# Shared-expert units: hidden product kept in SBUF, in the spent raw-weight buffer, instead of in place in the up PSUM bank

A Trainium2 kernel in raw Bass, reviewed for correctness before it was run.

## The reference

~~~python
import numpy as np
import jax
import jax.numpy as jnp
def _softmax(x, axis=-1):
    return jax.nn.softmax(x, axis=axis)
def _gelu(x):
    return jax.nn.gelu(x, approximate=True)
def _silu(x):
    return jax.nn.silu(x)
def _sigmoid(x):
    return jax.nn.sigmoid(x)
def _layernorm(x, axis=-1, eps=1e-05):
    m = jnp.mean(x, axis=axis, keepdims=True)
    v = jnp.var(x, axis=axis, keepdims=True)
    return (x - m) / jnp.sqrt(v + eps)
def _scatter_add(tgt, idx, src, axis=0):
    return tgt.at[idx].add(src)
def _segment_sum(src, seg, n):
    return jax.ops.segment_sum(src, seg, n)
kernel_name = 'mk_cond_resid_d4_seqx_r8_8c8696'
def setup_inputs(seed: int=0):
    np.random.seed(seed)
    _w = jnp.asarray
    def _rec_inputs():
        import jax
        import jax.numpy as jnp
        _rk = jax.random.key(seed)
        x = 7.22e-05 + 1 * jax.random.normal(jax.random.fold_in(_rk, 1), (8, 256, 128), jnp.float32)
        _lenS = 256 - jax.random.randint(jax.random.fold_in(_rk, 7), (8,), 0, max(1, 256 // 4) + 1, jnp.int32)
        _lenS2 = 256 - jax.random.randint(jax.random.fold_in(_rk, 8), (8,), 0, max(1, 256 // 4) + 1, jnp.int32)
        cond_8 = jax.random.uniform(jax.random.fold_in(_rk, 11), (8, 8), jnp.float32, 0.0, 0.999837)
        return (x, cond_8)
    x, cond_8 = _rec_inputs()
    def _L0_cond_setup():
        import jax, jax.numpy as jnp
        import numpy as np
        key = jax.random.key(seed)
        k1, k2, k3, k4, k5 = jax.random.split(key, 5)
        B, N, T, O, G = (32, 32, 128, 128, 8)
        x = jax.random.normal(k1, (B, N, T), dtype=jnp.float32)
        y = jax.random.uniform(k2, (B, G), dtype=jnp.float32)
        weight = jax.random.normal(k3, (G, O, T), dtype=jnp.float32) * (1.0 / np.sqrt(T))
        mask = jax.random.uniform(k4, (O, T), dtype=jnp.float32)
        bias = jax.random.normal(k5, (O,), dtype=jnp.float32)
        return {'x': x, 'y': y, 'weight': weight, 'mask': mask, 'bias': bias}
    _L0_cond_all = _L0_cond_setup()
    _L0_cond_in = {k: v for k, v in _L0_cond_all.items() if k in ('weight', 'mask', 'bias')}
    del _L0_cond_all
    def _L1_cond_setup():
        import jax, jax.numpy as jnp
        import numpy as np
        R = 16
        ALPHA = 32.0
        SCALING = ALPHA / R
        key = jax.random.key(seed)
        ks = jax.random.split(key, 6)
        B, T, C, O, E = (16, 1500, 128, 128, 8)
        x = jax.random.normal(ks[0], (B, T, C), dtype=jnp.float32)
        w = jax.random.uniform(ks[1], (B, E), dtype=jnp.float32)
        W_base = jax.random.normal(ks[2], (O, C), dtype=jnp.float32) * 0.02
        b_base = jax.random.normal(ks[3], (O,), dtype=jnp.float32) * 0.02
        As = jax.random.normal(ks[4], (E, R, C), dtype=jnp.float32) * 0.02
        Bs = jax.random.normal(ks[5], (E, O, R), dtype=jnp.float32) * 0.02
        return {'x': x, 'w': w, 'W_base': W_base, 'b_base': b_base, 'As': As, 'Bs': Bs}
    _L1_cond_all = _L1_cond_setup()
    _L1_cond_in = {k: v for k, v in _L1_cond_all.items() if k in ('W_base', 'b_base', 'As', 'Bs')}
    del _L1_cond_all
    def _L2_cond_setup():
        import jax, jax.numpy as jnp
        import numpy as np
        TOP_K = 2
        NUM_MOE_LAYERS = 12
        def _gemma_mlp(x, gate_w, up_w, down_w):
            g = jnp.einsum('bsh,hi->bsi', x, gate_w)
            u = jnp.einsum('bsh,hi->bsi', x, up_w)
            return jnp.einsum('bsi,ih->bsh', jax.nn.gelu(g, approximate=True) * u, down_w)
        key = jax.random.key(seed)
        ks = jax.random.split(key, 8)
        B, S, H, I, E = (32, 32, 128, 512, 8)
        std = 0.02
        return {'x': jax.random.normal(ks[0], (B, S, H), jnp.float32), 'router_logits': jax.random.normal(ks[1], (B, E), jnp.float32), 'skill_gate': jax.random.normal(ks[2], (E, H, I), jnp.float32) * std, 'skill_up': jax.random.normal(ks[3], (E, H, I), jnp.float32) * std, 'skill_down': jax.random.normal(ks[4], (E, I, H), jnp.float32) * std, 'shared_gate': jax.random.normal(ks[5], (H, I), jnp.float32) * std, 'shared_up': jax.random.normal(ks[6], (H, I), jnp.float32) * std, 'shared_down': jax.random.normal(ks[7], (I, H), jnp.float32) * std}
    _L2_cond_all = _L2_cond_setup()
    _L2_cond_in = {k: v for k, v in _L2_cond_all.items() if k in ('skill_gate', 'skill_up', 'skill_down', 'shared_gate', 'shared_up', 'shared_down')}
    del _L2_cond_all
    def _L3_cond_setup():
        import jax, jax.numpy as jnp
        import numpy as np
        B, S, D = (16, 256, 128)
        E, H = (8, 256)
        key = jax.random.key(seed)
        ks = jax.random.split(key, 8)
        scale = 0.02
        x = jax.random.normal(ks[0], (B, S, D), dtype=jnp.float32)
        opcode_onehot = jax.random.uniform(ks[1], (B, E), dtype=jnp.float32)
        W_up = jax.random.normal(ks[2], (E, H, D), dtype=jnp.float32) * scale
        b_up = jnp.zeros((E, H), dtype=jnp.float32)
        W_gate = jax.random.normal(ks[3], (E, H, D), dtype=jnp.float32) * scale
        b_gate = jnp.zeros((E, H), dtype=jnp.float32)
        W_down = jax.random.normal(ks[4], (E, D, H), dtype=jnp.float32) * scale
        b_down = jnp.zeros((E, D), dtype=jnp.float32)
        return {'x': x, 'opcode_onehot': opcode_onehot, 'W_up': W_up, 'b_up': b_up, 'W_gate': W_gate, 'b_gate': b_gate, 'W_down': W_down, 'b_down': b_down}
    _L3_cond_all = _L3_cond_setup()
    _L3_cond_in = {k: v for k, v in _L3_cond_all.items() if k in ('W_up', 'b_up', 'W_gate', 'b_gate', 'W_down', 'b_down')}
    del _L3_cond_all
    return {'x': x, 'cond_8': cond_8, 'L0_cond_weight': _L0_cond_in['weight'], 'L0_cond_mask': _L0_cond_in['mask'], 'L0_cond_bias': _L0_cond_in['bias'], 'L1_cond_W_base': _L1_cond_in['W_base'], 'L1_cond_b_base': _L1_cond_in['b_base'], 'L1_cond_As': _L1_cond_in['As'], 'L1_cond_Bs': _L1_cond_in['Bs'], 'L2_cond_skill_gate': _L2_cond_in['skill_gate'], 'L2_cond_skill_up': _L2_cond_in['skill_up'], 'L2_cond_skill_down': _L2_cond_in['skill_down'], 'L2_cond_shared_gate': _L2_cond_in['shared_gate'], 'L2_cond_shared_up': _L2_cond_in['shared_up'], 'L2_cond_shared_down': _L2_cond_in['shared_down'], 'L3_cond_W_up': _L3_cond_in['W_up'], 'L3_cond_b_up': _L3_cond_in['b_up'], 'L3_cond_W_gate': _L3_cond_in['W_gate'], 'L3_cond_b_gate': _L3_cond_in['b_gate'], 'L3_cond_W_down': _L3_cond_in['W_down'], 'L3_cond_b_down': _L3_cond_in['b_down']}
def reference(x, cond_8, L0_cond_weight, L0_cond_mask, L0_cond_bias, L1_cond_W_base, L1_cond_b_base, L1_cond_As, L1_cond_Bs, L2_cond_skill_gate, L2_cond_skill_up, L2_cond_skill_down, L2_cond_shared_gate, L2_cond_shared_up, L2_cond_shared_down, L3_cond_W_up, L3_cond_b_up, L3_cond_W_gate, L3_cond_b_gate, L3_cond_W_down, L3_cond_b_down):
    import jax
    import jax.numpy as jnp
    def _L0_cond_ref(x, y, weight, mask, bias):
        import jax, jax.numpy as jnp
        import numpy as np
        masked_w = weight * mask[None, :, :]
        w_bot = jnp.einsum('bg,got->bot', y, masked_w)
        return jnp.einsum('bnt,bot->bno', x, w_bot) + bias
    def _L1_cond_ref(x, w, W_base, b_base, As, Bs):
        import jax, jax.numpy as jnp
        import numpy as np
        R = 16
        ALPHA = 32.0
        SCALING = ALPHA / R
        out = jnp.einsum('btc,oc->bto', x, W_base) + b_base
        h = jnp.einsum('btc,erc->bter', x, As)
        lora = jnp.einsum('bter,eor,be->bto', h, Bs, w)
        return out + lora * SCALING
    def _L2_cond_ref(x, router_logits, skill_gate, skill_up, skill_down, shared_gate, shared_up, shared_down):
        import jax, jax.numpy as jnp
        import numpy as np
        TOP_K = 2
        NUM_MOE_LAYERS = 12
        def _gemma_mlp(x, gate_w, up_w, down_w):
            g = jnp.einsum('bsh,hi->bsi', x, gate_w)
            u = jnp.einsum('bsh,hi->bsi', x, up_w)
            return jnp.einsum('bsi,ih->bsh', jax.nn.gelu(g, approximate=True) * u, down_w)
        B = x.shape[0]
        E = skill_gate.shape[0]
        rw = jax.nn.softmax(router_logits.astype(jnp.float32), axis=-1)
        w, sel = jax.lax.top_k(rw, TOP_K)
        w = w / w.sum(axis=-1, keepdims=True)
        w = w.astype(x.dtype)
        scale = 1.0 / NUM_MOE_LAYERS
        w = scale * w + (1.0 - scale) * jax.lax.stop_gradient(w)
        dense_w = jnp.zeros((B, E), x.dtype).at[jnp.arange(B)[:, None], sel].add(w)
        def step(acc, params):
            g, u, d, we = params
            return (acc + we[:, None, None] * _gemma_mlp(x, g, u, d), None)
        out, _ = jax.lax.scan(step, jnp.zeros_like(x), (skill_gate, skill_up, skill_down, dense_w.T))
        out = out + _gemma_mlp(x, shared_gate, shared_up, shared_down)
        return out
    def _L3_cond_ref(x, opcode_onehot, W_up, b_up, W_gate, b_gate, W_down, b_down):
        import jax, jax.numpy as jnp
        import numpy as np
        B, S, D = (16, 256, 128)
        E, H = (8, 256)
        expert = jnp.argmax(opcode_onehot, axis=-1)
        wu, bu = (W_up[expert], b_up[expert])
        wg, bg = (W_gate[expert], b_gate[expert])
        wd, bd = (W_down[expert], b_down[expert])
        up = jnp.einsum('bsd,bhd->bsh', x, wu) + bu[:, None, :]
        gate = jnp.einsum('bsd,bhd->bsh', x, wg) + bg[:, None, :]
        hidden = jax.nn.silu(up) * gate
        out = jnp.einsum('bsh,bdh->bsd', hidden, wd) + bd[:, None, :]
        return out
    x = x + _L0_cond_ref(x, cond_8, L0_cond_weight, L0_cond_mask, L0_cond_bias)
    x = x + _L1_cond_ref(x, cond_8, L1_cond_W_base, L1_cond_b_base, L1_cond_As, L1_cond_Bs)
    x = x + _L2_cond_ref(x, cond_8, L2_cond_skill_gate, L2_cond_skill_up, L2_cond_skill_down, L2_cond_shared_gate, L2_cond_shared_up, L2_cond_shared_down)
    x = x + _L3_cond_ref(x, cond_8, L3_cond_W_up, L3_cond_b_up, L3_cond_W_gate, L3_cond_b_gate, L3_cond_W_down, L3_cond_b_down)
    return x
_drawn_inputs = setup_inputs
def setup_inputs(seed=0):
    import zlib
    import numpy as np
    out = dict(_drawn_inputs(seed))
    spreads = {'L3_cond_b_up': (0.0, 0.8), 'L3_cond_b_gate': (0.0, 0.8), 'L3_cond_b_down': (0.0, 0.322)}
    factors = {'L1_cond_b_base': 4.871,
     'L2_cond_skill_gate': 3.502,
     'L2_cond_skill_up': 3.439,
     'L2_cond_skill_down': 3.378,
     'L3_cond_W_up': 3.686,
     'L3_cond_W_gate': 3.691,
     'L3_cond_W_down': 3.583,
     'L2_cond_shared_gate': 2.737,
     'L2_cond_shared_down': 2.678}
    for name, (base, spread) in spreads.items():
        noise = np.random.default_rng([zlib.crc32(name.encode()), seed]).standard_normal(out[name].shape)
        drawn = base * np.exp(spread * noise) if base else spread * noise
        out[name] = jnp.asarray(drawn.astype(out[name].dtype))
    for name, factor in factors.items():
        out[name] = (out[name] * factor).astype(out[name].dtype)
    return out
~~~

## The kernel before

This version passed the check below.

Parts that the change does not touch are left out, as marked.

~~~python
from contextlib import ExitStack
import numpy as np
import concourse.bass as bass
from concourse import mybir
F32 = mybir.dt.float32
F32R = mybir.dt.float32r
I32 = mybir.dt.int32
ALU = mybir.AluOpType
ACT = mybir.ActivationFunctionType
AX_X = mybir.AxisListType.X
P = 128
B, S, D = 8, 256, 128
E = 8
RANK = 16
LORA_SCALE = 32.0 / RANK
I_MOE = 512
H_L3 = 256
TOKENS = B * S
PAIR = 2 * S
PAIRS = B // 2
SLAB = 3 * 256
SLAB_GU = 512
WIDE = 2 * SLAB_GU + 256
RAW_AT = SLAB_GU
DOWN_AT = 2 * SLAB_GU
HALVES = I_MOE // 256
SLABS_EXPERTS = E * HALVES
SLABS_L3 = E
MOE_LAYER_SCALE = 1.0 / 12
TBLK = D // RANK
UNITS_SHARED = PAIRS * 4
UNITS_ROUTED = B * 4
PREPS = UNITS_ROUTED + B
R0 = UNITS_SHARED
T0 = UNITS_SHARED + UNITS_ROUTED
W_SLOTS = 4
H_SLOTS = 4
DOWN_LAG = 3
ACC_AT = 2
ACC_BIAS = 2
WARM_UP = (256, 256, 128)
HI_UNIT = {2: 0, 3: 1, 5: 2, 6: 3, 8: 4, 9: 5, 10: 6, 11: 7}
# ... lines 43 to 45 left out
BIAS_POOL_Q = 1
BIAS_DVE_Q = 8
POOL_SUMS = (0, 1, 2, 4)
FINISHED = (3, 5, 6, 7)
DMA = 16
C_COND = 0
C_ROW = C_COND + B * E
C_DIAG = C_ROW + B
C_RANK = C_DIAG + B * RANK
C_VECS = C_RANK + E
C_W = C_VECS + 2 + 5 * E
C_COLS = C_W + 2 * P
def build(nc, x_first, first_in, second_in, third_in, fourth_in, x_rest, slabs_moe, slabs_l3, slabs_shared, outT):
    with ExitStack() as ctx:
        def sb(name, shape, dt=F32):
            return ctx.enter_context(nc.sbuf_tensor(name, shape, dt))
        def bank(name):
            return ctx.enter_context(nc.psum_tensor(name, [P, 512], F32))
        def sem(name):
            return ctx.enter_context(nc.semaphore(name))
        slabs = sb("slabs", [P, SLABS_EXPERTS + SLABS_L3, WIDE])
        sh_raw = sb("sh_raw", [P, HALVES * SLAB])
        scratch = slabs[:, SLABS_EXPERTS + 3:, :].rearrange("p s w -> p (s w)")
        taken = [0]
        def early(*shape):
# ... lines 71 to 73 left out
            part = scratch[:, at:at + n]
            return part if len(shape) == 1 else part.rearrange("p (a b) -> p a b", b=shape[1])
        x_res = sb("x_res", [P, TOKENS])
        cond_all = sb("cond_all", [P, C_COLS])
# ... lines 78 to 109 left out
        one_hot = sb("one_hot", [P, B, E])
        rest = sb("rest", [P, B, E])
        shift_pick = sb("shift_pick", [P, 2, B])
        exp_pick = sb("exp_pick", [P, 2, B])
        w_pick = sb("w_pick", [P, 2, B])
        w_sum = sb("w_sum", [P, B])
        w_norm = sb("w_norm", [P, 2, B])
        w_part = sb("w_part", [P, 2, B])
        w_rest = sb("w_rest", [P, 2, B])
        w_route = sb("w_route", [P, 2 * B])
        slab_at = sb("slab_at", [1, PREPS], I32)
        bias_prod = sb("bias_prod", [P, 5, B, E])
        bias_b = sb("bias_b", [P, 5, B])
        sh_hi = sb("sh_hi", [P, HALVES * SLAB], F32R)
        sh_lo = sb("sh_lo", [P, HALVES * SLAB], F32R)
        w_gu = sb("w_gu", [P, W_SLOTS, 2 * SLAB_GU], F32R)
        dn_hi = sb("dn_hi", [P, W_SLOTS, 256], F32R)
        dn_lo = sb("dn_lo", [P, W_SLOTS, 256], F32R)
        h_act = sb("h_act", [P, 2, 512])
        h_pair = sb("h_pair", [P, H_SLOTS, 2, 512], F32R)
        h_hi, h_lo = h_pair[:, :, 0, :], h_pair[:, :, 1, :]
        out_part = sb("out_part", [P, 2, S])
        table_first = sb("table_first", [P, 2])
        gate_ps = [bank("gate0"), bank("gate1")]
        up_ps = [bank("up0"), bank("up1"), bank("up2"), bank("up3")]
        acc_ps = ctx.enter_context(nc.psum_tensor("acc", [P, 2 * 512], F32))
        l3_up = [up_ps[0], up_ps[1], up_ps[3]]
        last_gate = [gate_ps[1][:, 0:S], gate_ps[0][:, 0:S]]
        last_up = [up_ps[1][:, 0:S], acc_ps[:, 512 + S:1024]]
        m_first_banks = [up_ps[0][:, 0:P], gate_ps[0][:, 0:P]]
        m_banks = [None, gate_ps[1][:, 0:S], up_ps[1][:, 0:S], acc_ps[:, S:2 * S]]
        d_first, d_second, d_third, d_fourth, d_x, d_x_rest = (
            sem(n) for n in ("d_first", "d_second", "d_third", "d_fourth", "d_x", "d_x_rest"))
        d_expert = [sem(f"d_expert{e}") for e in range(E)]
        d_l3 = [sem(f"d_l3_{k}") for k in range(E // 2)]
        d_gu = [sem(f"d_gu{k}") for k in range(W_SLOTS)]
        moe_hi, moe_lo = sem("moe_hi"), sem("moe_lo")
        l3_hi, l3_lo = sem("l3_hi"), sem("l3_lo")
        d_shared = [sem("d_shared0"), sem("d_shared1")]
        d_out, half_added = sem("d_out"), sem("half_added")
        dve_step, zeros_ready = sem("dve_step"), sem("zeros_ready")
        scaled_ready, bias_prod_ready = sem("scaled_ready"), sem("bias_prod_ready")
        bw_ready, base_ready = sem("bw_ready"), sem("base_ready")
        pool_step = sem("pool_step")
        top1_ready, top2_ready, second_ready, hit_ready, key_ready, first_ready = (
            sem(n) for n in ("top1_ready", "top2_ready", "second_ready", "hit_ready", "key_ready", "first_ready"))
        sum_ready, total_ready, scale_ready, route_ready = (
            sem(n) for n in ("sum_ready", "total_ready", "scale_ready", "route_ready"))
        w0_sum, lora_sum = sem("w0_sum"), sem("lora_sum")
        w0_ready, r1_ready = sem("w0_ready"), sem("r1_ready")
        m_sum, m_ready = sem("m_sum"), sem("m_ready")
        r1_first, m_first_sum, m_first = sem("r1_first"), sem("m_first_sum"), sem("m_first")
        a_bias_sum, a_bias_ready, c_sum = sem("a_bias_sum"), sem("a_bias_ready"), sem("c_sum")
        x2_first_sum, x2_sum, x2_ready, x2_hi_half, x2_hi, x2_lo = (
            sem(n) for n in ("x2_first_sum", "x2_sum", "x2_ready", "x2_hi_half", "x2_hi", "x2_lo"))
        shift_ready, exp_ready, table_ready = sem("shift_ready"), sem("exp_ready"), sem("table_ready")
        sh_hi_ready, sh_lo_ready = sem("sh_hi_ready"), sem("sh_lo_ready")
        gate_ready, up_ready = sem("gate_ready"), sem("up_ready")
        act_done, prod_done = sem("act_done"), sem("prod_done")
        h_hi_done, h_lo_done = sem("h_hi_done"), sem("h_lo_done")
        down_done = sem("down_done")
        acc_read = sem("acc_read")
        wd_hi_done, wd_lo_done = sem("wd_hi_done"), sem("wd_lo_done")
        biased, summed, finished = sem("biased"), sem("summed"), sem("finished")
        x3_hi, x3_lo = sem("x3_hi"), sem("x3_lo")
        block = ctx.enter_context(nc.Block())
        def acc(group, n):
            return acc_ps[:, bass.ds((group % 2) * 512, n)]
        def l3_acc(t):
            return (acc(0, S), acc(1, S), up_ps[2][:, 0:S], acc(0, S), up_ps[3][:, 0:S], gate_ps[1][:, 0:S],
                    gate_ps[0][:, 0:S], up_ps[0][:, 0:S])[t]
        def slab_of(engine, q):
            return engine.value_load(slab_at[0:1, bass.ds(q, 1)], min_val=0,
                                     max_val=(SLABS_EXPERTS + SLABS_L3 - 1) * WIDE)
        def slab_cols(at, offset, n):
            return slabs_flat[:, bass.ds(at + offset, n)]
        def hi_part(first, n):
            return slabs[:, first:first + n, 0:SLAB_GU]
        def raw_part(first, n):
            return slabs[:, first:first + n, RAW_AT:RAW_AT + SLAB_GU]
        def x2_ps(b):
            if b < 2:
                return up_ps[2 + b][:, 0:S]
            return acc_ps[:, 512 + (b % 2) * S:512 + (b % 2 + 1) * S]
        def h_of(u):
            return up_ps[u % 4][:] if u < T0 else l3_up[(u - T0) % 3][:]
        def rows(ap, b):
            return ap.unsqueeze(1).to_broadcast([P, b, ap.shape[-1]])
        slabs_flat = slabs[:].rearrange("p s w -> p (s w)")
        @block.sync
        def _(sp):
            sp.dma_start(cond_all[:, :], first_in).then_inc(d_first, DMA)
            sp.dma_start(second_sb[:, :, :], second_in).then_inc(d_second, DMA)
            sp.dma_start(third_sb[:, :, :], third_in).then_inc(d_third, DMA)
            sp.dma_start(fourth_sb[:, :, :], fourth_in).then_inc(d_fourth, DMA)
            sp.dma_start(x_res[:, 0:PAIR], x_first).then_inc(d_x, DMA)
            sp.dma_start(sh_raw[:, 0:SLAB], slabs_shared[0]).then_inc(d_shared[0], DMA)
            sp.dma_start(sh_raw[:, SLAB:], slabs_shared[1]).then_inc(d_shared[1], DMA)
            sp.dma_start(x_res[:, PAIR:], x_rest).then_inc(d_x_rest, DMA)
            for e in range(E):
                sp.dma_start(slabs[:, 2 * e:2 * e + 2, RAW_AT:], slabs_moe[:, 2 * e:2 * e + 2, :]).then_inc(d_expert[e], DMA)
            for k in range(E // 2):
                if k == 1:
                    sp.wait_ge(x2_sum, PAIRS - 1)
                first = SLABS_EXPERTS + 2 * k
                sp.dma_start(slabs[:, first:first + 2, RAW_AT:], slabs_l3[:, 2 * k:2 * k + 2, :]).then_inc(d_l3[k], DMA)
            sp.wait_ge(table_ready, 1)
            sp.wait_ge(moe_lo, E)
            for q in range(PREPS):
                if q == UNITS_ROUTED:
                    sp.wait_ge(l3_lo, E // 2)
                if q >= W_SLOTS:
                    sp.wait_ge(up_ready, R0 + q - W_SLOTS + 1)
                at = slab_of(sp, q)
                sp.dma_start(w_gu[:, q % W_SLOTS, :].bitcast(F32),
                             slab_cols(at, 0, 2 * SLAB_GU)).then_inc(d_gu[q % W_SLOTS], DMA)
            for t in (0, 1, 2, 3, 5, 6, 7):
                if t in POOL_SUMS:
                    sp.wait_ge(summed, POOL_SUMS.index(t) + 1)
                else:
                    sp.wait_ge(finished, FINISHED.index(t) + 1)
                at = slice(t * S, (t + 1) * S)
                sp.dma_start(outT[:, at], x_res[:, at]).then_inc(d_out, DMA)
            sp.wait_ge(d_out, B * DMA)
        @block.tensor
        def _(pe):
            def mm(out, lhsT, rhs, start, stop):
                return nc.tensor.matmul(out, lhsT, rhs, start=start, stop=stop)
            def split_product(out, a_hi, a_lo, b_hi, b_lo, start=True, stop=True):
                mm(out, a_hi, b_hi, start, False)
                mm(out, a_hi, b_lo, False, False)
                return mm(out, a_lo, b_hi, False, stop)
            pe.wait_ge(zeros_ready, 1)
            for n in WARM_UP:
                mm(acc_ps[:, 0:n], zeros[:], zeros[:, 0:1].to_broadcast([P, n]), True, True)
            for k in range(TBLK):
                if k == 0:
                    pe.wait_ge(d_first, DMA)
                elif k == 2:
                    pe.wait_ge(d_second, DMA)
                elif k == 6:
                    pe.wait_ge(d_third, DMA)
                block_sum = mm(up_ps[2 + k // 4][:, (k % 4) * P:(k % 4 + 1) * P], w_l0_blocks[k], y_diag, True, True)
                if k % 4 == 3:
                    block_sum.then_inc(w0_sum, 1)
            def lora(out, first_b, n):
                mm(out, lora_a, lora_bw[:, first_b:first_b + n, :].rearrange("p b o -> p (b o)"),
                   True, True).then_inc(lora_sum, 1)
            pe.wait_ge(bw_ready, 1)
            lora(gate_ps[0][:, 0:S], 0, 2)
            pe.wait_ge(d_fourth, DMA)
            mm(acc_ps[:, 512:512 + B], lora_aT, bias_l0.to_broadcast([P, B]), True, True).then_inc(a_bias_sum, 1)
            pe.wait_ge(bw_ready, 2)
            lora(gate_ps[1][:], 2, 4)
            def first_matrix():
                pe.wait_ge(w0_ready, 2)
                for b in range(2):
                    pe.wait_ge(r1_first, b + 1)
                    mm(m_first_banks[b], w0_b[:, b, :], r1_b[:, b, :], True, True).then_inc(m_first_sum, 1)
            def matrix(p):
                pe.wait_ge(r1_ready, 2)
                pe.wait_ge(w0_ready, 4)
                if p == 3:
                    pe.wait_ge(acc_read, ACC_BIAS)
                for b in (2 * p, 2 * p + 1):
                    at = (b % 2) * P
                    last = mm(m_banks[p][:, at:at + P], w0_b[:, b, :], r1_b[:, b, :], True, True)
                last.then_inc(m_sum, 1)
            first_matrix()
            pe.wait_ge(bw_ready, 3)
            lora(up_ps[1][:, 0:S], 6, 2)
            pe.wait_ge(base_ready, 1)
            pe.wait_ge(a_bias_ready, 1)
# ... lines 283 to 306 left out
            def up_free(u):
                if u in (2, 3):
                    pe.wait_ge(x2_ready, 1)
                    pe.wait_ge(x2_lo, 1)
                elif u >= T0:
                    pe.wait_ge(h_lo_done, (T0 - 3, T0 - 2, T0)[u - T0] if u < T0 + 3 else u - 2)
                elif u >= 4:
                    pe.wait_ge(h_lo_done, u - 3)
            def up_bank(u):
                return up_ps[u % 4] if u < T0 else l3_up[(u - T0) % 3]
            def shared_up(p, c):
                u = 4 * p + c
# ... lines 319 to 321 left out
                tok = bass.ds(p * PAIR, PAIR)
                for out, off, done in ((gate_ps[c % 2], 0, gate_ready), (up_ps[c], 256, up_ready)):
                    w = slice(at + off, at + off + P)
                    split_product(out[:], sh_hi[:, w], sh_lo[:, w], x_hi[:, tok], x_lo[:, tok]).then_inc(done, 1)
            def first_shared_up():
                pe.wait_ge(x2_hi_half, 1)
                pe.wait_ge(x2_hi, 1)
                parts = ((gate_ps[0], slice(0, P), gate_ready), (up_ps[0], slice(256, 256 + P), up_ready))
                for out, w, _ in parts:
                    mm(out[:], sh_hi[:, w], x_hi[:, 0:PAIR], True, False)
                pe.wait_ge(sh_lo_ready, 1)
                for out, w, _ in parts:
                    mm(out[:], sh_lo[:, w], x_hi[:, 0:PAIR], False, False)
# ... lines 335 to 337 left out
            def hidden_split(u):
                pe.wait_ge(h_hi_done, u + 1)
                pe.wait_ge(h_lo_done, u + 1)
            def acc_bank_free(group):
                pe.wait_ge(acc_read, group + 1)
# ... lines 343 to 358 left out
            def gate_up_split(q, off):
                slot = q % W_SLOTS
                return (w_gu[:, slot, off:off + P], w_gu[:, slot, SLAB_GU + off:SLAB_GU + off + P])
            def slab_up(u, q, b):
                gate_free(u)
# ... lines 364 to 382 left out
            def routed_down(q):
# ... lines 384 to 390 left out
                def both(c, start, stop):
                    w, h = slice(c * P, (c + 1) * P), slice(c * S, (c + 1) * S)
                    return mm(acc(b, 512), dn_hi[:, q % W_SLOTS, w], h_pair[:, slot, :, h], start, stop)
                def low(c):
                    w, h = slice(c * P, (c + 1) * P), slice(c * S, (c + 1) * S)
# ... lines 396 to 406 left out
            x2(X2_AFTER_UNIT[0])
            for u in range(1, UNITS_SHARED):
                p, c = u // 4, u % 4
                if p == 0:
                    pe.wait_ge(sh_hi_ready, c // 2 + 1)
                    pe.wait_ge(sh_lo_ready, c // 2 + 1)
                    pe.wait_ge(m_ready, 2)
                if c == 0:
# ... lines 415 to 427 left out
            def l3_down(t):
                if t < 2:
                    acc_bank_free(PAIRS + B + t)
                elif t == 2:
                    pe.wait_ge(h_lo_done, T0 - 1)
                elif t == 3:
                    pe.wait_ge(biased, 1)
                elif t == 4:
                    pe.wait_ge(h_lo_done, T0 + 6)
                else:
                    pe.wait_ge(act_done, T0 + 2 * (B - 1) + t - 4)
# ... lines 439 to 453 left out
            def last_down():
# ... lines 455 to 457 left out
                for c in range(2):
                    pe.wait_ge(h_hi_done, T0 + t + 1 + c)
                    pe.wait_ge(h_lo_done, T0 + t + 1 + c)
                    w = slice(c * P, (c + 1) * P)
                    h = slice(c * S, (c + 1) * S)
# ... lines 463 to 480 left out
        def _(act):
# ... lines 482 to 489 left out
            def round_shared(k):
                act.wait_ge(d_shared[k], DMA)
                at = slice(k * SLAB, (k + 1) * SLAB)
                nc.scalar.activation(sh_hi[:, at], sh_raw[:, at], ACT.Copy).then_inc(sh_hi_ready, 1)
            def round_x2(p):
                act.wait_ge(x2_sum, p)
# ... lines 496 to 507 left out
            def gelu(u):
                act.wait_ge(gate_ready, u + 1)
                if u >= 2:
                    act.wait_ge(prod_done, u - 1)
                nc.scalar.activation(h_act[:, u % 2, :], gate_ps[u % 2][:], ACT.Gelu_apprx_tanh).then_inc(act_done, 1)
            def round_h(u):
                act.wait_ge(prod_done, u + 1)
                if u >= H_SLOTS:
                    act.wait_ge(down_done, u + 1 - H_SLOTS)
                nc.scalar.activation(h_hi[:, u % H_SLOTS, :], h_of(u), ACT.Copy).then_inc(h_hi_done, 1)
            def round_expert(e):
                act.wait_ge(d_expert[e], DMA)
# ... lines 520 to 530 left out
            gelu(0)
            for u in range(1, UNITS_SHARED):
                if u - 1 in X2_AFTER_UNIT:
                    round_x2(X2_AFTER_UNIT[u - 1])
# ... lines 535 to 552 left out
            for t in range(B - 1):
# ... lines 554 to 558 left out
                for c in range(2):
                    nc.scalar.activation(h_act[:, t % 2, c * S:(c + 1) * S],
                                         gate_ps[t % 2][:, c * S:(c + 1) * S], ACT.Silu,
                                         bias=bias_b[:, c, t:t + 1]).then_inc(act_done, 1)
# ... lines 563 to 567 left out
            for c in range(2):
                act.wait_ge(gate_ready, u + 1 + c)
                nc.scalar.activation(h_act[:, t % 2, c * S:(c + 1) * S], last_gate[c], ACT.Silu,
                                     bias=bias_b[:, c, t:t + 1]).then_inc(act_done, 1)
                if c == 0:
# ... lines 573 to 583 left out
        def _(pool):
            steps = [0]
            def then(ins):
                steps[0] += 1
                ins.then_inc(pool_step, 1)
                pool.wait_ge(pool_step, steps[0])
            def over_e(ap):
                return ap.unsqueeze(2).to_broadcast([P, B, E])
            def lo_shared(k):
                at = slice(k * SLAB, (k + 1) * SLAB)
                pool.wait_ge(d_shared[k], DMA)
                pool.wait_ge(sh_hi_ready, k + 1)
                nc.gpsimd.tensor_tensor(sh_lo[:, at], sh_raw[:, at],
                                        sh_hi[:, at].bitcast(F32), ALU.subtract).then_inc(sh_lo_ready, 1)
            pool.wait_ge(top1_ready, 1)
            nc.gpsimd.tensor_tensor(shifted[:], cond_sb, over_e(top1[:]), ALU.subtract).then_inc(shift_ready, 1)
            pool.wait_ge(d_fourth, DMA)
            nc.gpsimd.tensor_tensor(base_i[:], ident, w_baseT, ALU.add).then_inc(base_ready, 1)
            pool.wait_ge(hit_ready, 1)
            nc.gpsimd.tensor_tensor(key[:], hit[:, 1], rows(rank_e, B), ALU.mult).then_inc(key_ready, 1)
            lo_shared(0)
            pool.wait_ge(first_ready, 1)
            table = slab_at[0:1, 0:UNITS_ROUTED].rearrange("p (b k h) -> p k b h", k=2, h=HALVES)
            for k in range(2):
                for h in range(HALVES):
                    nc.gpsimd.tensor_scalar(table[:, k, :, h], first[0:1, k], -float(HALVES * WIDE),
                                            float((E * HALVES + h) * WIDE), ALU.mult, ALU.add)
            nc.gpsimd.tensor_scalar(slab_at[0:1, UNITS_ROUTED:], first[0:1, 0], -float(WIDE),
                                    float((SLABS_EXPERTS + E) * WIDE), ALU.mult, ALU.add).then_inc(table_ready, 1)
            lo_shared(1)
            pool.wait_ge(second_ready, 1)
            pool.wait_ge(sum_ready, 1)
            then(nc.gpsimd.tensor_tensor(w_pick[:], exp_pick[:], rows(exp_sum[:], 2), ALU.mult))
            nc.gpsimd.tensor_tensor(w_sum[:], w_pick[:, 0], w_pick[:, 1], ALU.add).then_inc(total_ready, 1)
            pool.wait_ge(scale_ready, 1)
            then(nc.gpsimd.tensor_tensor(w_norm[:], w_pick[:], rows(w_sum[:], 2), ALU.mult))
            nc.gpsimd.tensor_scalar(w_part[:], w_norm[:], 1.0 - MOE_LAYER_SCALE, None, ALU.mult)
            then(nc.gpsimd.tensor_scalar(w_rest[:], w_norm[:], MOE_LAYER_SCALE, None, ALU.mult))
            nc.gpsimd.tensor_tensor(w_route[:].rearrange("p (b k) -> p k b", k=2), w_rest[:], w_part[:],
                                    ALU.add).then_inc(route_ready, 1)
# ... lines 624 to 643 left out
            for q in range(UNITS_ROUTED):
                lo_down(q)
                if q == BIAS_POOL_Q:
                    for k in range(5):
                        nc.gpsimd.tensor_tensor(bias_prod[:, k], rows(bias_l3[:, k], B), one_hot[:],
                                                ALU.mult).then_inc(bias_prod_ready, 1)
                if q in LO_L3_Q:
                    lo_l3(LO_L3_Q[q])
# ... lines 652 to 666 left out
        def _(dve):
            V = nc.vector
            steps = [0]
            def then(ins):
                steps[0] += 1
                ins.then_inc(dve_step, 1)
                dve.wait_ge(dve_step, steps[0])
            def over_e(ap):
                return ap.unsqueeze(2).to_broadcast([P, B, E])
            def choose_biases():
                then(V.tensor_reduce(bias_b[:], bias_prod[:], AX_X, ALU.add))
            V.memset(zeros[:], 0.0).then_inc(zeros_ready, 1)
            V.memset(shift_pick[:, 0], 0.0).then_inc(zeros_ready, 1)
            dve.wait_ge(d_first, DMA)
            V.tensor_scalar(cond_scaled[:], cond_row, LORA_SCALE, None, ALU.mult).then_inc(scaled_ready, 1)
            V.tensor_reduce(top1[:], cond_sb, AX_X, ALU.max).then_inc(top1_ready, 1)
            dve.wait_ge(top1_ready, 1)
            then(V.tensor_tensor(hit[:, 0], cond_sb, over_e(top1[:]), ALU.is_equal))
            then(V.tensor_tensor(key[:], hit[:, 0], rows(rank_e, B), ALU.mult))
            then(V.tensor_reduce(first[:, 0], key[:], AX_X, ALU.max))
            then(V.tensor_tensor(one_hot[:], rows(rank_e, B), over_e(first[:, 0]), ALU.is_equal))
            dve.wait_ge(d_third, DMA)
            def mask_w0(k, first_b, n):
                dve.wait_ge(w0_sum, k + 1)
                kk = slice(4 * k, 4 * k + 4)
                V.tensor_tensor(
                    w0_b[:].rearrange("o b (k t) -> o k b t", t=RANK)[:, kk, first_b:first_b + n],
                    up_ps[2 + k][:].rearrange("o (k b t) -> o k b t", k=4, t=RANK)[:, :, first_b:first_b + n],
                    mask.rearrange("o (k t) -> o k t", t=RANK)[:, kk].unsqueeze(2).to_broadcast([P, 4, n, RANK]),
                    ALU.mult).then_inc(w0_ready, 1)
            mask_w0(0, 0, 2)
            dve.wait_ge(shift_ready, 1)
            then(V.scalar_tensor_tensor(rest[:], one_hot[:], -3.0e38, shifted[:], ALU.mult, ALU.add))
            V.tensor_reduce(shift_pick[:, 1], rest[:], AX_X, ALU.max).then_inc(top2_ready, 1)
            dve.wait_ge(top2_ready, 1)
            V.tensor_tensor(hit[:, 1], rest[:], over_e(shift_pick[:, 1]), ALU.is_equal).then_inc(hit_ready, 1)
            mask_w0(1, 0, 2)
            dve.wait_ge(base_ready, 1)
            def add_base(k, first_b, n, bank):
                dve.wait_ge(lora_sum, k + 1)
                V.tensor_tensor(r1_b[:, first_b:first_b + n, :], bank.rearrange("c (b o) -> c b o", b=n),
                                rows(base_i[:], n), ALU.add).then_inc(r1_ready, 1)
            def combine(k):
                dve.wait_ge(m_sum, k)
                bb = slice(2 * k, 2 * k + 2)
                V.tensor_tensor(m_b[:, bb, :], m_banks[k].rearrange("c (b o) -> c b o", b=2),
                                r1_b[:, bb, :], ALU.add).then_inc(m_ready, 1)
            dve.wait_ge(lora_sum, 1)
            for b in range(2):
                V.tensor_tensor(r1_b[:, b, :], gate_ps[0][:, b * P:(b + 1) * P], base_i[:], ALU.add).then_inc(r1_first, 1)
            dve.wait_ge(a_bias_sum, 1)
            V.tensor_tensor(a_bias_y[:], acc_ps[:, 512:512 + B], cond_scaled[:], ALU.mult).then_inc(a_bias_ready, 1)
            mask_w0(0, 2, 6)
            dve.wait_ge(r1_first, 2)
            for b in range(2):
                dve.wait_ge(m_first_sum, b + 1)
                V.tensor_tensor(m_b[:, b, :], m_first_banks[b], r1_b[:, b, :], ALU.add).then_inc(m_first, 1)
            mask_w0(1, 2, 6)
            add_base(1, 2, 4, gate_ps[1][:])
            dve.wait_ge(c_sum, 1)
            V.tensor_scalar(c_b[:], acc_ps[:, 0:B], bias_l1, None, ALU.add).then_inc(acc_read, ACC_BIAS)
            add_base(2, 6, 2, up_ps[1][:, 0:S])
            dve.wait_ge(key_ready, 1)
            V.tensor_reduce(first[:, 1], key[:], AX_X, ALU.max).then_inc(first_ready, 1)
            dve.wait_ge(acc_read, ACC_BIAS)
            dve.wait_ge(x2_first_sum, 2)
            V.tensor_scalar(x_hi[:, S:2 * S], x2_ps(1), c_b[:, 1:2], None, ALU.add).then_inc(x2_hi, 1)
            def split_x2(p):
                dve.wait_ge(x2_hi, p + 1)
                for b in (2 * p, 2 * p + 1):
                    at = slice(b * S, (b + 1) * S)
                    last = V.scalar_tensor_tensor(x_lo[:, at], x2_ps(b), c_b[:, b:b + 1], x_hi[:, at].bitcast(F32),
                                                  ALU.add, ALU.subtract)
                last.then_inc(x2_lo, 1)
            def keep_x2(p):
                for b in (2 * p, 2 * p + 1):
                    at = slice(b * S, (b + 1) * S)
                    last = V.tensor_scalar(x_res[:, at], x2_ps(b), c_b[:, b:b + 1], None, ALU.add)
                last.then_inc(x2_ready, 1)
            dve.wait_ge(x2_hi_half, 1)
            split_x2(0)
            dve.wait_ge(r1_ready, 2)
            combine(1)
            combine(2)
            keep_x2(0)
            def lo_h(u):
                dve.wait_ge(h_hi_done, u + 1)
                V.tensor_tensor(h_lo[:, u % H_SLOTS, :], h_of(u),
                                h_hi[:, u % H_SLOTS, :].bitcast(F32), ALU.subtract).then_inc(h_lo_done, 1)
            def product(u, weight=None):
                k = u % 2
                dve.wait_ge(act_done, u + 1)
                dve.wait_ge(up_ready, u + 1)
                if weight is None:
                    ins = V.tensor_tensor(h_of(u), h_act[:, k, :], h_of(u), ALU.mult)
                else:
                    ins = V.scalar_tensor_tensor(h_of(u), h_act[:, k, :], weight, h_of(u), ALU.mult, ALU.mult)
                ins.then_inc(prod_done, 1)
            def add_acc(group, n, down):
                at = slice(group * n, (group + 1) * n)
                dve.wait_ge(down_done, down)
                V.tensor_tensor(x_res[:, at], acc(group, n), x_res[:, at], ALU.add).then_inc(acc_read, 1)
            def add_halves(b, down):
                at = slice(b * S, (b + 1) * S)
                dve.wait_ge(down_done, down)
                V.tensor_tensor(x_res[:, at], acc(b, 512)[:, S:2 * S], x_res[:, at], ALU.add).then_inc(half_added, 1)
                dve.wait_ge(half_added, b + 1)
                V.tensor_tensor(x_res[:, at], acc(b, S), x_res[:, at], ALU.add).then_inc(acc_read, 1)
            def round_x3(b):
                dve.wait_ge(acc_read, ACC_BIAS + PAIRS + b + 1)
                at = slice(b * S, (b + 1) * S)
                V.tensor_copy(x_hi[:, at], x_res[:, at]).then_inc(x3_hi, 1)
            def weigh():
                dve.wait_ge(exp_ready, 1)
                then(V.tensor_reduce(exp_sum[:], expd[:], AX_X, ALU.add))
                V.reciprocal(exp_sum[:], exp_sum[:]).then_inc(sum_ready, 1)
            def normalise():
                dve.wait_ge(total_ready, 1)
                V.reciprocal(w_sum[:], w_sum[:]).then_inc(scale_ready, 1)
            weigh()
            product(0)
            combine(3)
            for u in range(1, UNITS_SHARED):
                if u == 2:
                    normalise()
                if u - 1 in X2_AFTER_UNIT:
                    split_x2(X2_AFTER_UNIT[u - 1])
                    if u > 1:
                        keep_x2(X2_AFTER_UNIT[u - 1])
                product(u)
                lo_h(u - 1)
                if u == 1:
                    keep_x2(X2_AFTER_UNIT[0])
                if u >= 4 and u % 4 == ACC_AT:
                    add_acc(u // 4 - 1, PAIR, u - ACC_AT)
            dve.wait_ge(route_ready, 1)
            for q in range(UNITS_ROUTED):
                b, j = q // 4, q % 4
                product(R0 + q, w_route[:, 2 * b + j // 2:2 * b + j // 2 + 1])
                lo_h(R0 + q - 1)
                if q == BIAS_DVE_Q:
                    dve.wait_ge(bias_prod_ready, 5)
                    choose_biases()
                if j == ACC_AT:
                    if b == 0:
                        add_acc(PAIRS - 1, PAIR, R0)
                    else:
                        add_halves(b - 1, R0 + 4 * b)
                if j == 3 and b > 0:
                    round_x3(b - 1)
            def finish(t):
                dve.wait_ge(down_done, T0 + t + 1)
                at = slice(t * S, (t + 1) * S)
                V.scalar_tensor_tensor(x_res[:, at], l3_acc(t), bias_b[:, 4, t:t + 1], x_res[:, at],
                                       ALU.add, ALU.add).then_inc(finished, 1)
            for t in range(B - 1):
                u = T0 + t
                dve.wait_ge(up_ready, u + 1)
                for c in range(2):
                    dve.wait_ge(act_done, T0 + 2 * t + c + 1)
                    at = slice(c * S, (c + 1) * S)
                    last = V.scalar_tensor_tensor(h_of(u)[:, at], h_of(u)[:, at], bias_b[:, 2 + c, t:t + 1],
                                                  h_act[:, t % 2, at], ALU.add, ALU.mult)
                last.then_inc(prod_done, 1)
                lo_h(u - 1)
                if t == ACC_AT:
                    add_halves(B - 1, T0)
                if t == ACC_AT + 1:
                    round_x3(B - 1)
            finish(3)
            t = B - 1
            u = T0 + t
            for c in range(2):
                dve.wait_ge(act_done, T0 + 2 * t + c + 1)
                dve.wait_ge(up_ready, u + 1 + c)
                at = slice(c * S, (c + 1) * S)
                V.scalar_tensor_tensor(last_up[c], last_up[c], bias_b[:, 2 + c, t:t + 1],
                                       h_act[:, t % 2, at], ALU.add, ALU.mult).then_inc(prod_done, 1)
                if c == 0:
                    lo_h(u - 1)
            for c in range(2):
                dve.wait_ge(h_hi_done, u + 1 + c)
                h = slice(c * S, (c + 1) * S)
                V.tensor_tensor(h_lo[:, t % 4, h], last_up[c], h_hi[:, t % 4, h].bitcast(F32),
                                ALU.subtract).then_inc(h_lo_done, 1)
            for t in range(5, B):
                finish(t)
def cond_layout(cond, vecs, w_l0):
# ... lines 855 to 863 left out
    c[:, C_W:] = w_l0.reshape(P, 2 * P)
    return c
def kernel(x, cond_8, L0_cond_weight, L0_cond_mask, L0_cond_bias, L1_cond_W_base, L1_cond_b_base,
           L1_cond_As, L1_cond_Bs, L2_cond_skill_gate, L2_cond_skill_up, L2_cond_skill_down,
# ... lines 868 to 873 left out
    def moe_slabs(gate, up, down):
        n = gate.shape[0]
        cols = [w.reshape(n, D, HALVES, 256).transpose(1, 0, 2, 3) for w in (gate, up)]
        rows = down.reshape(n, HALVES, 2, P, D).transpose(3, 0, 1, 2, 4).reshape(P, n, HALVES, 2 * D)
        return cat([*cols, rows], axis=3).reshape(P, n * HALVES, SLAB)
    up3, gate3 = (a(w).transpose(2, 0, 1) for w in (L3_cond_W_up, L3_cond_W_gate))
    down3 = a(L3_cond_W_down).transpose(2, 0, 1).reshape(2, P, E, D).transpose(1, 2, 0, 3).reshape(P, E, 2 * D)
# ... lines 881 to 899 left out
    args = {k: nc.dram_tensor(k, v.shape, F32, kind="ExternalInput").ap() for k, v in data.items()}
    outT = nc.dram_tensor("outT", (P, TOKENS), F32, kind="ExternalOutput").ap()
    build(nc, outT=outT, **args)
    r = run_bass_kernel_spmd(nc, [data], core_ids=[0])
    got = r.results[0]["outT"]
    return np.ascontiguousarray(got.reshape(P, B, S).transpose(1, 2, 0))
~~~

## The change

For the sixteen shared-expert units, the product of the GELU output and the up projection is written to SBUF instead of back into the up bank in PSUM. The raw shared weights in `sh_raw` are dead once their high and low parts exist, and their 1536 columns make exactly three 512-column slots, used in rotation as `u % 3`. The rounding on ScalarE and the subtraction on VectorE then read the hidden values from SBUF. New waits in `product` hold the first writes until the raw weights have been consumed, and later writes until the slot's previous values have been split.

~~~diff
--- before.py
+++ after.py
@@ -191,8 +191,10 @@
             if b < 2:
                 return up_ps[2 + b][:, 0:S]
             return acc_ps[:, 512 + (b % 2) * S:512 + (b % 2 + 1) * S]
         def h_of(u):
+            if u < UNITS_SHARED:
+                return sh_raw[:, (u % 3) * 512:(u % 3 + 1) * 512]
             return up_ps[u % 4][:] if u < T0 else l3_up[(u - T0) % 3][:]
         def rows(ap, b):
             return ap.unsqueeze(1).to_broadcast([P, b, ap.shape[-1]])
         slabs_flat = slabs[:].rearrange("p s w -> p (s w)")
@@ -757,9 +759,13 @@
                 k = u % 2
                 dve.wait_ge(act_done, u + 1)
                 dve.wait_ge(up_ready, u + 1)
                 if weight is None:
-                    ins = V.tensor_tensor(h_of(u), h_act[:, k, :], h_of(u), ALU.mult)
+                    if u < 2:
+                        dve.wait_ge(sh_lo_ready, u + 1)
+                    elif u > 2:
+                        dve.wait_ge(h_lo_done, u - 2)
+                    ins = V.tensor_tensor(h_of(u), h_act[:, k, :], up_ps[u % 4][:], ALU.mult)
                 else:
                     ins = V.scalar_tensor_tensor(h_of(u), h_act[:, k, :], weight, h_of(u), ALU.mult, ALU.mult)
                 ins.then_inc(prod_done, 1)
             def add_acc(group, n, down):
~~~

## The check

The check is the build for the chip, then a run in the instruction-level simulator with its race detector on. The run must end, and the outputs must be finite and agree with the reference within bounds. The ways it can end:

A. it passes
B. a data race: two accesses to the same memory (SBUF, PSUM or DRAM) that nothing orders, a PSUM bank conflict among them
C. a semaphore race: a wait that different increments can meet, or an increment or clear that is not ordered with a wait and can change what the wait sees
D. deadlock or hang: instructions wait on each other for ever, whether the build finds the cycle, the simulator stops, or the run times out
E. NaN or inf turns up in an output or on the way
F. wrong values: finite, but they differ from the reference by more than the check allows
G. a read of memory that was never written or still holds another tile's data, or an access out of bounds
H. the build refuses the kernel: no space, an operand or instruction that the hardware rules do not allow, or a check of the builder such as low-precision accumulation
I. the chip stops the program with an error

## The review, before the run

**Slot bounds.** `sh_raw` is `[P, HALVES * SLAB]` = 2 × 768 = 1536 fp32 columns. Slots `(u % 3) * 512` cover 0–512, 512–1024 and 1024–1536, so nothing goes out of bounds. Slot 0 lies in half 0 (0–768), slot 1 crosses both halves, and slot 2 lies in half 1.

**First write of each slot, the riskiest place.** The earlier users of `sh_raw` are two DMAs, `round_shared(k)` on ScalarE and `lo_shared(k)` on Pool.
- `lo_shared(k)` waits on `d_shared[k]` and on `sh_hi_ready, k + 1`, then raises `sh_lo_ready` itself. Reaching k + 1 therefore puts the DMA, the ScalarE read and the Pool read of half k in the past.
- `product(0)` waits for 1 and writes only half 0.
- `product(1)` waits for 2, which is needed because slot 1 reaches column 1024.
- `product(2)` has no new wait, but VectorE already passed `sh_lo_ready >= 2` in `product(1)`, earlier in the same queue.
- The PE reads `sh_hi` and `sh_lo`, never `sh_raw`.

**Slot reuse.** `product(u)` for u > 2 waits `h_lo_done, u - 2`, which means `lo_h(0)` to `lo_h(u-3)` are complete.
- The previous tenant of the slot is unit u − 3. Its readers are `round_h(u-3)` and `lo_h(u-3)`.
- `lo_h(u-3)` waits `h_hi_done, u - 2`, so the ScalarE read is ordered too. For u = 3 the wait is 1, which is `lo_h(0)`.
- When `product(u)` is reached, `lo_h(u-2)` has already been issued in iteration u − 1. The target is always below what VectorE has queued, so it cannot wait on itself for ever.

**Read after write.** `round_h(u)` waits `prod_done, u + 1`. `lo_h(u)` waits on `round_h(u)`. Both use `h_of(u)`, so they follow the move.

**PSUM up banks.** `product` now reads `up_ps[u % 4]`, the same bank as `up_bank(u)`. `up_free(u)` still waits `h_lo_done, u - 3` for u ≥ 4, which implies that `product(u-4)` has finished reading. This is stricter than necessary but safe. Units 2 and 3 keep their waits on `x2_ready` and `x2_lo`. ScalarE no longer reads these banks for shared units, so there are fewer chances of a bank conflict.

**Change to routed units.** `lo_h(15)` runs at q = 0 and reads `sh_raw` slot 0, where `product(15)` wrote. `product(16)` onward takes the weighted branch, where `h_of` is `up_ps[u % 4]` for input and output. `up_free(16)` waits for 13, so `product(12)` is finished with bank 0. Layer 3 paths have u ≥ 48 and are unchanged.

**Deadlock.** The one new cross-engine edge that matters is `product(1)` on `sh_lo_ready >= 2`.
- Pool reaches `lo_shared(1)` after `top1_ready`, `hit_ready` and `first_ready`, all raised by VectorE before `product(0)`.
- Pool's waits on `second_ready` and `sum_ready` come later.
- It also needs `round_shared(1)`, whose call site is not shown. The PE demands `sh_hi_ready >= 2` before unit 2, so ScalarE must issue it before `gelu(2)`.
- Only a placement after `round_h(1)` yet before `gelu(2)` would close a cycle. This deserves the least trust, though such a placement would be odd.

**Semaphores.** `sh_lo_ready` rises only on Pool and `h_lo_done` only on VectorE, each in program order. No increments were added or removed.

**Operands and numerics.** `product` has one PSUM input, within the one-PSUM-input limit on the Trainium skill's "PSUM — Partial Sum Buffer" page. `lo_h` now has two SBUF inputs, both starting at partition 0, so the different-quadrant hang on the skill's "VectorE: DVE Perf Modes" page does not apply. It may contend with Pool, which costs only time. `sh_raw` is fp32 like the bank, so values do not change. Every slot is fully written before it is read.

Chances: A 93%, B 2.5%, C 0.5%, D 2%, E 0.3%, F 0.7%, G 0.5%, H 0.4%, I 0.1%.

Forecast: A.

## The result

The version passed the check. It also gave the right result on a Trainium2 chip.

## An earlier try

An earlier version of this change failed with a data race:

~~~text
RaceCondition: Single-core race (core 0)
WRITE(sh_raw) without proper synchronization with prior op READ(sh_raw) which is DVE instruction #39, but this WRITE is only synchronized with DVE instructions through #34.
Prior Instruction I-3906 : DVE TensorTensor wait:S[h_hi_done]>=1 out=[dt.float32r@h_pair_set+512:[[4096, 128], [1, 512]]] in=[dt.float32@sh_raw_set:[[1536, 128], [1, 512]], dt.float32@h_pair_set:[[4096, 128], [1, 512]]] op=AluOpType.subtract  update:S[h_lo_done]++1
Current Instruction I-3913 : DVE TensorTensor wait:S[up_ready]>=3 out=[dt.float32@sh_raw_set:[[1536, 128], [1, 512]]] in=[dt.float32@h_act_set:[[1024, 128], [1, 512]], dt.float32@up2_set:[[512, 128], [1, 512]]] op=AluOpType.mult  update:S[prod_done]++1
~~~

From that version to this one:

~~~diff
--- before.py
+++ after.py
@@ -187,19 +187,19 @@
             return slabs[:, first:first + n, 0:SLAB_GU]
         def raw_part(first, n):
             return slabs[:, first:first + n, RAW_AT:RAW_AT + SLAB_GU]
         def x2_ps(b):
             if b < 2:
                 return up_ps[2 + b][:, 0:S]
             return acc_ps[:, 512 + (b % 2) * S:512 + (b % 2 + 1) * S]
         def h_of(u):
             if u < UNITS_SHARED:
-                return sh_raw[:, (u % 2) * SLAB:(u % 2) * SLAB + 512]
+                return sh_raw[:, (u % 3) * 512:(u % 3 + 1) * 512]
             return up_ps[u % 4][:] if u < T0 else l3_up[(u - T0) % 3][:]
         def rows(ap, b):
             return ap.unsqueeze(1).to_broadcast([P, b, ap.shape[-1]])
         slabs_flat = slabs[:].rearrange("p s w -> p (s w)")
         @block.sync
         def _(sp):
             sp.dma_start(cond_all[:, :], first_in).then_inc(d_first, DMA)
             sp.dma_start(second_sb[:, :, :], second_in).then_inc(d_second, DMA)
             sp.dma_start(third_sb[:, :, :], third_in).then_inc(d_third, DMA)
@@ -756,18 +756,20 @@
                 V.tensor_tensor(h_lo[:, u % H_SLOTS, :], h_of(u),
                                 h_hi[:, u % H_SLOTS, :].bitcast(F32), ALU.subtract).then_inc(h_lo_done, 1)
             def product(u, weight=None):
                 k = u % 2
                 dve.wait_ge(act_done, u + 1)
                 dve.wait_ge(up_ready, u + 1)
                 if weight is None:
                     if u < 2:
                         dve.wait_ge(sh_lo_ready, u + 1)
+                    elif u > 2:
+                        dve.wait_ge(h_lo_done, u - 2)
                     ins = V.tensor_tensor(h_of(u), h_act[:, k, :], up_ps[u % 4][:], ALU.mult)
                 else:
                     ins = V.scalar_tensor_tensor(h_of(u), h_act[:, k, :], weight, h_of(u), ALU.mult, ALU.mult)
                 ins.then_inc(prod_done, 1)
             def add_acc(group, n, down):
                 at = slice(group * n, (group + 1) * n)
                 dve.wait_ge(down_done, down)
                 V.tensor_tensor(x_res[:, at], acc(group, n), x_res[:, at], ALU.add).then_inc(acc_read, 1)
             def add_halves(b, down):
~~~

## Which parts matter

Each of these was run through the same check:

- the change without its part at lines 195 to 195 (from `return up_ps[u % 4][:] if u < T0 else l3_up[(u - T0) % 3][:]`) of the kernel before: passed the check
- the change without its part at lines 761 to 761 (from `ins = V.tensor_tensor(h_of(u), h_act[:, k, :], h_of(u), ALU.mult)`) of the kernel before: failed with a data race ("RaceCondition: Single-core race (core 0) / WRITE(sh_raw) without proper synchronization with prior op READ(sh_raw) which is Pool instruction #15, but this WRITE is only synchronized with Pool instructions through #9. / Prior Instruction I-3077 :  PL TensorTensor wait:S[sh_hi_ready]>=2 out=[dt.float32r@sh_lo_set+768:[[1536, 128], [1, 768]]] in=[dt.float32@sh_raw_set+768:[[1536, 128], [1, 768]], dt.float32@sh_hi_set+768:[[1536, 128], [1, 768]]] op=AluOpType.subtract  update:S[sh_lo_ready]++1")

## Why

**First write over the raw weights.** The three slots cover columns 0–512, 512–1024 and 1024–1536 of `sh_raw`, while `lo_shared(1)` on Pool reads 768–1536. `product(1)` therefore overwrites 256 columns that this read covers.

`dve.wait_ge(sh_lo_ready, u + 1)` asks for 2 at u = 1, and `lo_shared(1)` raises that count when it finishes. ScalarE's earlier read is covered too, because `lo_shared(k)` first waits on `sh_hi_ready, k + 1`.

The run without the part at line 761 shows what happens otherwise. It fails on `WRITE(sh_raw)` against the Pool read of `sh_raw_set+768`, synchronized only through Pool #9 where #15 was needed. The writer is not printed, but the code points to `product(1)`:
- `product(0)` ends at column 512 and does not touch that half.
- `product(2)` follows `up_ready >= 3`. PE starts unit 2 only after `pe.wait_ge(sh_lo_ready, c // 2 + 1)`, which is 2.
- `product(1)` follows PE's unit 1, which waits only for 1.

By the same reading, `product(0)` already gets `sh_lo_ready >= 1` through `first_shared_up`, so its explicit wait may be redundant (not run). That run also dropped the `up_ps[u % 4]` input and the reuse wait. The race it reports belongs to the missing first-write wait.

**Reuse of a slot.** The earlier try used two slots and no reuse wait. It failed when the product with `up_ready >= 3`, which is `product(2)`, overwrote `sh_raw` columns 0–512 without being ordered after their read by the subtraction with `h_hi_done >= 1`, which is `lo_h(0)`. Both are VectorE instructions in program order, and the detector did not accept that order.

Now unit u reuses the slot of unit u − 3, and `dve.wait_ge(h_lo_done, u - 2)` requires `lo_h(0)` to `lo_h(u-3)` to have finished. ScalarE's read of the slot is covered as well, since `lo_h(u-3)` itself waits on `h_hi_done`. For u = 3 the value is 1, which is exactly the read that raced before.

Writing `u - 3` would be one short. The printed indirect paths are also one short: `gelu(u)` waits on `prod_done, u - 1`, which is `product(u-2)` and is issued before `lo_h(u-3)`. For shared units from u = 4 on, `up_free(u)` waits on `h_lo_done, u - 3`; at u = 3 it waits on `x2_ready` and `x2_lo`, which do not cover `lo_h(0)`.

**The up banks and the values.** `product` takes its input from `up_ps[u % 4][:]`. PE rewrites that bank at unit u + 4 after `h_lo_done, u + 1`. That count needs `lo_h(u)`, which waits on `round_h(u)`, which waits on `prod_done, u + 1`. The same chain orders the write of the slot before both of its reads.

**No hang.** When `product(u)` waits for `h_lo_done` u − 2, `lo_h(u-3)` is already earlier in VectorE's queue. For `sh_lo_ready >= 2`, Pool's needs from VectorE (`top1_ready`, `hit_ready`, `first_ready`) come before `product(0)`. The run without the `h_of` part kept every new wait, worked in place in PSUM as before, and passed.

**What stays open.** Three slots with the `elif` wait alone removed, and two slots with a wait of `u - 1`, were not run. The earlier try and this version differ in both respects at once. Left-out lines on ScalarE or PE may already supply the reuse order, so the need for that wait is not proved separately.

## On a chip

The version also gave the right result on a Trainium2 chip, so nothing about the values is left open for the inputs that were run; whether the raced versions would go wrong on silicon is not shown. Speed is not shown either: the Trainium skill's "SBUF — State Buffer" page says a VectorE instruction with two SBUF inputs contends with GpSimd reads, and `lo_h` for shared units now has two.

## The review in hindsight

The forecast was right. Two steps decided it. The first worked out slot 1 in columns: "`product(1)` waits for 2, which is needed because slot 1 reaches column 1024". The run without the part at line 761 reports a race on exactly that half's Pool read. The second matched the reuse distance to the wait: the previous tenant is unit u − 3, and `h_lo_done` at u − 2 includes `lo_h(u-3)`. The earlier try failed for want of that kind of wait.

The remaining doubt, where `round_shared(1)` stands on ScalarE, was stated with the one placement it found that would close a cycle and kept at 2%. The pass closes it. No real flaw shows.

## What to carry to other kernels

When a dead buffer is reused as a ring of slots, lay the slot boundaries over the old readers' ranges: a slot that crosses into the next half needs that half's completion count, not its own index. For each reuse, name every reader of the slot's old values, on every engine, and check that a semaphore wait, direct or through a chain, or an explicit drain covers each of those very instructions. A reader and a later writer on the same engine are no exception: here program order on VectorE was refused as a data race.
